# A change to a kernel

A Trainium2 kernel in raw Bass. Each change is traced through the code before it is run; then its result is given, and at the end why.

## The inputs

From the reference program:

~~~python
kernel_name = 'mk_adj_ffn_d4_adj_r2_65ee2d'
~~~

The reference program's inputs, by name, type and shape:

~~~text
x: float32 [16, 512, 128]
adj: float32 [512, 512]
L0_gnn_Wg0: float32 [128, 128]
L0_gnn_bg0: float32 [128]
L0_gnn_Wg1: float32 [128, 128]
L0_gnn_bg1: float32 [128]
L0_gnn_Wih: float32 [4, 512, 128]
L0_gnn_Whh: float32 [4, 512, 128]
L0_gnn_bih: float32 [4, 512]
L0_gnn_bhh: float32 [4, 512]
L0_ffn_Wg: float32 [8, 128]
L0_ffn_bg: float32 [8]
L0_ffn_W1: float32 [8, 512, 128]
L0_ffn_b1: float32 [8, 512]
L0_ffn_W2: float32 [8, 128, 512]
L0_ffn_b2: float32 [8, 128]
L1_gnn_alpha_train: float32 [512]
L1_gnn_w: float32 [128, 128]
L1_gnn_d: float32 [128]
L1_gnn_fc_in_w: float32 [128, 128]
L1_gnn_fc_in_b: float32 [128]
L1_ffn_Wr: float32 [128, 8]
L1_ffn_br: float32 [8]
L1_ffn_W1: float32 [8, 128, 256]
L1_ffn_b1: float32 [8, 256]
L1_ffn_W2: float32 [8, 256, 128]
L1_ffn_b2: float32 [8, 128]
L1_ffn_gamma: float32 [128]
L1_ffn_beta: float32 [128]
L2_gnn_W1: float32 [128, 128]
L2_gnn_b1: float32 [128]
L2_gnn_W2: float32 [128, 128]
L2_gnn_b2: float32 [128]
L2_ffn_Wg: float32 [128, 8]
L2_ffn_bg: float32 [8]
L2_ffn_bias: float32 [8]
L2_ffn_W1: float32 [8, 128, 256]
L2_ffn_b1: float32 [8, 256]
L2_ffn_W2: float32 [8, 256, 128]
L2_ffn_b2: float32 [8, 128]
L3_gnn_W_lin: float32 [128, 128]
L3_gnn_W_val: float32 [128, 128]
L3_gnn_a: float32 [4, 32]
L3_gnn_W_out: float32 [128, 128]
L3_gnn_src: int32 [256]
L3_gnn_dst: int32 [256]
L3_ffn_gamma: float32 [128]
L3_ffn_beta: float32 [128]
L3_ffn_Wr: float32 [128, 8]
L3_ffn_br: float32 [8]
L3_ffn_W1: float32 [8, 128, 256]
L3_ffn_b1: float32 [8, 256]
L3_ffn_W2: float32 [8, 256, 128]
L3_ffn_b2: float32 [8, 128]
~~~

## The kernel

This version passes the check below. Parts that the changes do not touch are left out, as marked.

~~~python
import math
from contextlib import ExitStack
import concourse.bass as bass
import numpy as np
from concourse import mybir
F32 = mybir.dt.float32
BF16 = mybir.dt.bfloat16
ALU = mybir.AluOpType
ACT = mybir.ActivationFunctionType
AX = mybir.AxisListType
P = 128
N = 512
NB = N // P
ds = bass.ds
# ... lines 15 to 30 left out
class Count:
    def __init__(self):
        self.n = 0
    def next(self):
        self.n += 1
        return self.n
    def restart(self):
        self.n = 0
def constants(nc, sb, C):
    C.ident = sb("ident", [P, P])
    C.ones = sb("ones", [P, P])
    C.zero = sb("zero", [P, 1])
    C.lneps = sb("lneps", [P, 1])
# ... lines 44 to 55 left out
def tridiagonalize(nc, C, adj_d, adjT_d, V, G, ER, DR, also):
# ... lines 57 to 59 left out
    with ExitStack() as ctx:
        def sb(name, shape, dt=F32):
            return ctx.enter_context(nc.sbuf_tensor("h_" + name, shape, dt))
        signal = ctx.enter_context(Signals(nc))
        def sem(name):
            return signal("h_" + name)
        A = sb("A", [P, NB, EDGE])
        AT = sb("AT", [P, NB, N])
# ... lines 68 to 101 left out
        ax = ctx.enter_context(nc.psum_tensor("h_ax", [P, NB, 3], F32))
# ... lines 103 to 105 left out
        loaded, made, ch, also_in = sem("loaded"), sem("masks_made"), sem("chain"), sem("also_in")
        root_in, root_out = sem("root_in"), sem("root_out")
        diag_in, row_out, row_sb = sem("diag_in"), sem("row_out"), sem("row_sb")
        ax_out = sem("ax_out")
        part_in, tot_out, dots_out = sem("part_in"), sem("tot_out"), sem("dots_out")
        sums_in, sr_out = sem("sums_in"), sem("sr_out")
        masks_in, scaled_in, scaled_out, kept = sem("masks_in"), sem("scaled_in"), sem("scaled_out"), sem("kept")
# ... lines 113 to 460 left out
def eigenvectors(nc, C, G, ER, DR, V, U, UT, begin):
    NS = 15
    ROUNDS = 4
    CH = 16
    W = NB * NS
    LEAF = 16
    HALF = N // 2
    CHUNKS = HALF // CH
    GRID = 4.0 / (P * W + 1)
    JS = 32
    with ExitStack() as zctx:
# ... lines 472 to 474 left out
        def sem(name):
            return signal("e_" + name)
        made, ch, root_in, root_out = sem("made"), sem("chain"), sem("root_in"), sem("root_out")
        D, E2, ES, t1, pos = keep("D", [P, N]), keep("E2", [P, N]), keep("ES", [P, N]), keep("t1", [P, N]), keep("pos", [P, N])
# ... lines 479 to 483 left out
            def sb(name, shape, dt=F32):
                return fctx.enter_context(nc.sbuf_tensor("e_" + name, shape, dt))
            rad, t2, jrow = sb("rad0", [P, N]), sb("t20", [P, N]), sb("jrow", [P, N])
            stepi = sb("stepi", [P, NB, NS])
            X, u, CNT = sb("X", [P, W]), sb("u", [P, 2, W]), sb("CNT", [P, W])
# ... lines 489 to 786 left out
        with ExitStack() as ctx:
            def sb(name, shape, dt=F32):
                return ctx.enter_context(nc.sbuf_tensor("e_" + name, shape, dt))
# ... lines 790 to 934 left out
            with ExitStack() as sctx:
# ... lines 936 to 938 left out
                ar, va, vb, tt, a2, mh, mx, k1, k2, x1, host, st = [s3(f"w{i}", N // LEAF // 2) for i in range(12)]
                bb, be = s3("bb", N // LEAF // 2), s3("be", N // LEAF // 2)
# ... lines 941 to 1071 left out
        with ExitStack() as ctx:
            def sb(name, shape, dt=F32):
                return ctx.enter_context(nc.sbuf_tensor("q_" + name, shape, dt))
            signal = ctx.enter_context(Signals(nc))
            def sem(name):
                return signal("q_" + name)
            PT = ctx.enter_context(nc.psum_tensor("q_PT", [P, NB, N], F32))
            PG = ctx.enter_context(nc.psum_tensor("q_PG", [P, 4, N], F32))
# ... lines 1080 to 1181 left out
B, S, D, T = 16, 512, 128, 64
# ... lines 1183 to 1186 left out
def load(nc, C, pairs, name="x"):
    with Signals(nc) as signal:
        done = signal(name + "_weights_in")
# ... lines 1190 to 1196 left out
def statistics(nc, C, signal, src, mean, rstd, name, pairs=()):
    with ExitStack() as ctx:
        st = ctx.enter_context(nc.sbuf_tensor(name + "_ln_st", [P, T, 6], F32))
# ... lines 1200 to 1203 left out
        ch, var_in, sd_out = signal(name + "_ln_chain"), signal(name + "_ln_var"), signal(name + "_ln_sd_out")
# ... lines 1205 to 1257 left out
def normalize(nc, dve, ch, done, dst, X, mean, rstd, tile0, n):
    for k in range(n):
        ins = nc.vector.tensor_scalar(dst[:, k, :], X[:, ds(tile0 + k, 1), :].rearrange("p o d -> p (o d)"),
                                      mean[:, ds(tile0 + k, 1)], rstd[:, ds(tile0 + k, 1)], ALU.subtract, ALU.mult)
    return ins
def top2(nc, dve, ch, done, LG, RI, n, rows, W, want_exp):
    V_ = nc.vector
# ... lines 1265 to 1305 left out
class Dense:
# ... lines 1307 to 1309 left out
        self.nc, self.X, self.hs, self.spill = nc, X, hs, spill
        self.slots = B * E * (F // P)
        self.FC = F // P
        def sb(nm, shape, dt=F32):
            return stack.enter_context(nc.sbuf_tensor(f"{name}_{nm}", shape, dt))
        signal = stack.enter_context(Signals(nc))
        def sem(nm):
            return signal(f"{name}_{nm}")
        self.W1, self.W2 = sb("W1", [P, E, F]), sb("W2", [P, E * F // P, D])
        self.b1, self.CB = sb("b1", [P, E * F // P]), sb("CB", [P, T, E])
        self.rows = sb("rows", [P, 2, S])
# ... lines 1321 to 1325 left out
    def front(self, C, w, name):
        nc, X, CB, spill = self.nc, self.X, self.CB, self.spill
        with ExitStack() as ctx:
            def sb(nm, shape, dt=F32):
                return ctx.enter_context(nc.sbuf_tensor(f"{name}_{nm}", shape, dt))
            signal = ctx.enter_context(Signals(nc))
            def sem(nm):
                return signal(f"{name}_{nm}")
            TB = P // E
            Wr, br, RI = sb("Wr", [P, E]), sb("br", [P, E]), sb("RI", [P, E])
            B2 = sb("B2", [P, TB, D])
            mean, rstd = sb("mean", [P, T]), sb("rstd", [P, T])
            XG, xts = sb("XG", [P, 2, GT, D]), sb("xts", [P, 4, S])
            LG, CT = sb("LG", [P, T, E]), sb("CT", [P, T // TB, P])
            W = {k: sb("r_" + k, [P, T])[:, :] for k in ("m", "d", "r", "w1")}
# ... lines 1341 to 1346 left out
            ch, ri_made = sem("ch"), sem("ri_made")
            xg_full, tp_full, xt_full, lg_full = sem("xg_full"), sem("tp_full"), sem("xt_full"), sem("lg_full")
# ... lines 1349 to 1362 left out
            with nc.Block() as block:
# ... lines 1364 to 1371 left out
                def _(dve):
# ... lines 1373 to 1387 left out
                    for k in range(B):
                        dve.wait_ge(b2_out, k + 1)
                        xs = X[:, k * GT:(k + 1) * GT, :].rearrange("p a b -> p (a b)")
# ... lines 1391 to 1405 left out
                def _(pe):
                    for g in range(B + 1):
# ... lines 1408 to 1414 left out
                        if g > 0:
                            pe.wait_ge(xt_full, g)
                            for k in range(GT):
                                at = ((g - 1) * GT + k) * E
# ... lines 1419 to 1426 left out
                    for k in range(B):
                        if k >= 2:
                            pe.wait_ge(b2_added, k - 1)
                        at = k % (TB // GT) * GT
# ... lines 1431 to 1459 left out
    def relu(self, act, s):
        s -= self.FROM_UP
        if 0 <= s < self.slots:
            unit, j = divmod(s, self.FC)
            col = unit % E * self.FC + j
            act.wait_ge(self.h_full, s + 1)
            self.nc.scalar.activation(self.hs[unit % 2][:, j, :], self.hp[s % 3][:, :], ACT.Relu,
                                      bias=self.b1[:, col:col + 1]).then_inc(self.hs_full, 1)
# ... lines 1468 to 1476 left out
def all_experts(nc, C, signal, X, XT, W1, W2, b1, b2, CB, name, F, func):
    NU, UC = E * F // 256, 2
    GT = 4
    with ExitStack() as bctx:
        def sb(nm, shape, dt=F32):
            return bctx.enter_context(nc.sbuf_tensor(f"{name}_{nm}", shape, dt))
        def sem(nm):
            return signal(f"{name}_{nm}")
# ... lines 1485 to 1493 left out
        ch2, warm = sem("ch2"), sem("warm")
        with nc.Block() as block:
            @block.tensor
            def _(pe):
                pe.sem_inc(y_free, 2)
                with pe.Fori(0, B) as g:
                    rows_t = XT[:, ds(g, 1), :].rearrange("p o s -> p (o s)")
                    def up(u):
                        for c in range(UC):
                            col = (u * UC + c) * P
# ... lines 1504 to 1533 left out
            def _(act):
                nc.scalar.activation(CT[:, 0:1], b2[:, 0:1], func).then_inc(warm, 1)
                act.wait_ge(warm, 1)
                with act.Fori(0, B) as g:
                    for u in range(NU):
                        for c in range(UC):
                            act.wait_ge(h_full, 1)
                            act.sem_inc(h_full, -1)
                            nc.scalar.activation(hs[:, u % 2, c, :], hp[:, u % 2, c, :], func,
                                                 bias=b1[:, u * UC + c:u * UC + c + 1]).then_inc(hs_full, 1)
# ... lines 1544 to 1548 left out
            def _(dve):
                V_ = nc.vector
                with dve.Fori(0, B) as g:
# ... lines 1552 to 1570 left out
                    xs = X[:, ds(g * GT, GT), :].rearrange("p a b -> p (a b)")
# ... lines 1572 to 1575 left out
def chosen_experts(nc, C, signal, X, XT, XG, mean, rstd, w, b2, CBT, BS, index, share, YB, name, F, func):
    GT, FC, BUF = 4, F // P, 3
    with ExitStack() as bctx:
        def sb(nm, shape, dt=F32):
            return bctx.enter_context(nc.sbuf_tensor(f"{name}_{nm}", shape, dt))
        def sem(nm):
            return signal(f"{name}_{nm}")
# ... lines 1583 to 1591 left out
        ch2, warm = sem("ch2"), sem("warm")
# ... lines 1593 to 1651 left out
def experts(nc, C, X, w, name, F, func, by_batch=False, affine=False, post=False):
    GT = 4
    with ExitStack() as ctx:
        def sb(nm, shape, dt=F32):
            return ctx.enter_context(nc.sbuf_tensor(f"{name}_{nm}", shape, dt))
        signal = ctx.enter_context(Signals(nc))
        def sem(nm):
            return signal(f"{name}_{nm}")
        if not by_batch:
            W1 = sb("W1", [P, E, F])
            W2 = sb("W2", [P, E * F // P, D])
        b1 = sb("b1", [P, E * F // P])
# ... lines 1664 to 1669 left out
        mean, rstd = sb("mean", [P, T]), sb("rstd", [P, T])
        XG = sb("XG", [P, 2, GT, D])
        xts = sb("xts", [P, 2, S])
        CB = sb("CB", [P, T, E])
        if by_batch:
            FC = F // P
# ... lines 1676 to 1688 left out
        with ExitStack() as actx:
# ... lines 1690 to 1692 left out
            xg_full, xg_free = [sem(f"xg_full{b}") for b in range(2)], [sem(f"xg_free{b}") for b in range(2)]
            tp_full, xt_full = [sem(f"tp_full{b}") for b in range(2)], [sem(f"xt_full{b}") for b in range(2)]
            ch, lg_full = sem("ch"), sem("lg_full")
            with nc.Block() as block:
                @block.vector
                def _(dve):
                    V_ = nc.vector
                    with dve.Fori(0, B // 2) as i:
                        done = Count()
                        for b in range(2):
# ... lines 1703 to 1705 left out
                            if affine:
                                ins.then_inc(ch, 1)
                                dve.wait_ge(ch, done.next())
                                V_.tensor_tensor(XG[:, b], XG[:, b], gm[:, :].unsqueeze(1).broadcast_to([P, GT, D]), ALU.mult).then_inc(ch, 1)
                                dve.wait_ge(ch, done.next())
                                ins = V_.tensor_tensor(XG[:, b], XG[:, b], bt[:, :].unsqueeze(1).broadcast_to([P, GT, D]), ALU.add)
                            ins.then_inc(xg_full[b], 1)
# ... lines 1713 to 1720 left out
                def _(pe):
                    for b in range(2):
                        pe.sem_inc(xg_free[b], 1)
                    with pe.Fori(0, B // 2) as i:
                        for b in range(2):
                            pe.wait_ge(xg_full[b], 1)
                            pe.sem_inc(xg_full[b], -1)
                            for k in range(GT):
                                ins = nc.tensor.transpose(tp[:, b, k * P:(k + 1) * P], XG[:, b, k, :], C.ident[:, :])
                            ins.then_inc(tp_full[b], 1)
                        if not by_batch:
                            for b in range(2):
                                pe.wait_ge(xt_full[b], 1)
                                pe.sem_inc(xt_full[b], -1)
                                for k in range(GT):
                                    ins = nc.tensor.matmul(lp[:, ds((i * 2 + b) * GT * E + k * E, E)], xts[:, b, k * P:(k + 1) * P],
# ... lines 1737 to 1739 left out
                def _(act):
                    with act.Fori(0, B // 2) as i:
                        for b in range(2):
                            act.wait_ge(tp_full[b], 1)
                            act.sem_inc(tp_full[b], -1)
                            ins = nc.scalar.copy(XT[:, ds(i * 2 + b, 1), :].rearrange("p o s -> p (o s)"), tp[:, b, :])
# ... lines 1746 to 1748 left out
            with ExitStack() as rctx:
                rows, n = (B, 1) if by_batch else (P, T)
# ... lines 1751 to 1754 left out
                W = {k: t[0:rows, 0:n] for k, t in tiles.items() if k in ("m", "d", "r", "w1")}
                W |= {k: tiles[k][0:rows, 0:n, :] for k in ("o1", "o2", "l2")}
# ... lines 1757 to 1771 left out
                with nc.Block() as block:
# ... lines 1773 to 1790 left out
                    if by_batch:
                        @block.tensor
                        def _(pe):
# ... lines 1794 to 1798 left out
                            nc.tensor.matmul(pb[0:B, 0:E], C.ones[0:B, 0:B], rw[:, 0, :], start=True, stop=True).then_inc(b_out, 1)
                            pe.wait_ge(b_in, 1)
                            pe.sem_clear(b_in)
                            nc.tensor.matmul(pb[:, 0:2 * P], C.ones[0:B, :], bd[:, :, :, :].rearrange("p c a b -> p (c a b)"),
                                             start=True, stop=True).then_inc(b_out, 1)
                            nc.tensor.transpose(pc8[0:E, 0:B], cbb[:, 0, :], C.ident[0:B, 0:B]).then_inc(b_out, 1)
                    @block.vector
                    def _(dve):
                        V_ = nc.vector
                        done = Count()
# ... lines 1809 to 1813 left out
                        if not by_batch:
                            brb = br[:, :].unsqueeze(1).broadcast_to([P, T, E])
                            V_.tensor_tensor(LG[:, :, :], LG[:, :, :], brb, ALU.add).then_inc(ch, 1)
                            dve.wait_ge(ch, done.next())
                            if "br2" in w:
                                V_.tensor_tensor(LG[:, :, :], LG[:, :, :],
                                                      br2[:, :].unsqueeze(1).broadcast_to([P, T, E]), ALU.add).then_inc(ch, 1)
                                dve.wait_ge(ch, done.next())
                            top2(nc, dve, ch, done, LG[:, :, :], RI, T, P, W, want_exp)
                        else:
                            CAP = float(-(-(B * S * 5) // (4 * E)))
                            def softmax(dst, x):
# ... lines 1826 to 1834 left out
                                V_.tensor_scalar(dst, ex[:, 0, :], c1[:, 2:3], None, ALU.mult).then_inc(ch, 1)
# ... lines 1836 to 1838 left out
                            V_.tensor_scalar(XM[:, :], XM[:, :], 1.0 / S, None, ALU.mult).then_inc(ch, 1)
# ... lines 1840 to 1849 left out
                            V_.tensor_scalar(lb[:, 0, :], pb[0:B, 0:E], float(S), None, ALU.mult).then_inc(ch, 1)
# ... lines 1851 to 1861 left out
                            for c, o in enumerate(("o1", "o2")):
                                V_.tensor_tensor(bd[:, c], bdm[:, :, :], W[o].broadcast_to([B, B, E]), ALU.mult).then_inc(ch, 1)
# ... lines 1864 to 1874 left out
                            for c in range(2):
                                V_.tensor_tensor(pickb[:, c, :, 0:E].rearrange("p b e -> p b e"), chosen[:, c],
                                                 RI[:, :].unsqueeze(1).broadcast_to([P, B, E]), ALU.mult).then_inc(ch, 1)
# ... lines 1878 to 1882 left out
                            for c in range(2):
                                for f in range(FC):
                                    V_.tensor_tensor(pickb[:, c, :, f * E:(f + 1) * E], chosen[:, c],
                                                     b1[:, f::FC].unsqueeze(1).broadcast_to([P, B, E]), ALU.mult).then_inc(ch, 1)
# ... lines 1887 to 1890 left out
                        done.restart()
        if by_batch:
            chosen_experts(nc, C, signal, X, XT, XG, mean, rstd, w, b2, CBT, BS, index, share, YB, name, F, func)
        else:
            all_experts(nc, C, signal, X, XT, W1, W2, b1, b2, CB, name, F, func)
        if post:
            statistics(nc, C, signal, YB, mean, rstd, name + "_post")
            with ExitStack() as pctx:
                ch3 = sem("ch3")
                with nc.Block() as block:
                    @block.vector
                    def _(dve):
                        V_ = nc.vector
                        with dve.Fori(0, B // 4) as i:
                            done = Count()
                            for b in range(4):
                                g, xg = i * 4 + b, XG[:, b % 2]
                                if b >= 2:
                                    dve.wait_ge(ch3, added[b - 2])
                                normalize(nc, dve, ch3, done, xg, YB, mean, rstd, g * GT, GT).then_inc(ch3, 1)
                                dve.wait_ge(ch3, done.next())
                                V_.tensor_tensor(xg, xg, gm[:, :].unsqueeze(1).broadcast_to([P, GT, D]), ALU.mult).then_inc(ch3, 1)
                                dve.wait_ge(ch3, done.next())
                                V_.tensor_tensor(xg, xg, bt[:, :].unsqueeze(1).broadcast_to([P, GT, D]), ALU.add).then_inc(ch3, 1)
                                dve.wait_ge(ch3, done.next())
                                xs = X[:, ds(g * GT, GT), :].rearrange("p a b -> p (a b)")
                                V_.tensor_tensor(xs, xs, flat(xg), ALU.add).then_inc(ch3, 1)
                                added = {**(added if b else {}), b: done.next()}
                            dve.wait_ge(ch3, done.n)
                            dve.sem_clear(ch3)
GT = 4
def diffusion_lstm(nc, C, X, w, adjT_d, name="g0"):
    with ExitStack() as ctx:
        def sb(nm, shape, dt=F32):
            return ctx.enter_context(nc.sbuf_tensor(f"{name}_{nm}", shape, dt))
        signal = ctx.enter_context(Signals(nc))
        def sem(nm):
            return signal(f"{name}_{nm}")
        AT = sb("AT", [P, NB, N])
        W0, W1 = sb("W0", [P, D]), sb("W1", [P, D])
        b0, b1 = sb("b0", [1, D]), sb("b1", [P, D])
        Wih, Whh = sb("Wih", [P, 4, 4 * D]), sb("Whh", [P, 4, 4 * D])
        bih, bhh = sb("bih", [P, 16]), sb("bhh", [P, 16])
        mean, rstd = sb("mean", [P, T]), sb("rstd", [P, T])
        rsum = sb("rsum", [1, N])
# ... lines 1936 to 2113 stand in the diff
        def sb(nm, shape, dt=F32):
            return ctx.enter_context(nc.sbuf_tensor(f"{name}_{nm}", shape, dt))
        signal = ctx.enter_context(Signals(nc))
        def sem(nm):
            return signal(f"{name}_{nm}")
        L1, L1T, L2T = sb("L1", [P, NB, N]), sb("L1T", [P, NB, N]), sb("L2T", [P, NB, N])
        L3, L3T, L6T = sb("L3", [P, NB, N]), sb("L3T", [P, NB, N]), sb("L6T", [P, NB, N])
        al, wT, wTd, dd = sb("al", [P, NB]), sb("wT", [P, D]), sb("wTd", [P, D]), sb("d", [P, 1])
        fcT, fc, fbC = sb("fcT", [P, D]), sb("fc", [P, D]), sb("fbC", [P, 1])
        a16, a78 = sb("a16", [P, NB]), sb("a78", [P, NB])
        R = sb("R", [P, STEPS + 1, D])
        Gm = sb("Gm", [P, STEPS + 1, D])
        Fr = sb("Fr", [1, STEPS + 1, D])
        yrow = sb("yrow", [1, 3, N])
        KC = sb("KC", [P, NB, D])
        mean, rstd = sb("mean", [P, T]), sb("rstd", [P, T])
        statistics(nc, C, signal, X, mean, rstd, name, [(L1[:, :, :], adj_d), (al[:, :], w["alpha"]), (wT[:, :], w["wT"]), (dd[:, :], w["d"]), (fcT[:, :], w["fcT"]),
                  (fc[:, :], w["fc"]), (fbC[:, :], w["bC"])])
        XG = sb("XG", [P, 2, GT, D])
        YT = sb("YT", [P, 2, 3, N])
        UU, VV = sb("UU", [P, NB, D]), sb("VV", [P, NB, D])
        Q = ctx.enter_context(nc.psum_tensor(f"{name}_Q", [P, NB, N], F32))
        TY = ctx.enter_context(nc.psum_tensor(f"{name}_TY", [P, 3, N], F32))
        PR = ctx.enter_context(nc.psum_tensor(f"{name}_PR", [P, N], F32))
        ch, sg = sem("ch"), sem("sg")
        l1_made, l1t_out, l1t_in, l2t_out, l2t_in, l3t_out, l3t_in, l3_out, l3_in, l6t_out, l6t_in = (sem(k) for k in (
            "l1_made", "l1t_out", "l1t_in", "l2t_out", "l2t_in", "l3t_out", "l3t_in", "l3_out", "l3_in", "l6t_out", "l6t_in"))
        wtd_in, r_out, r_in, fr_out, fr_in = sem("wtd_in"), sem("r_out"), sem("r_in"), sem("fr_out"), sem("fr_in")
        row_out, row_in, frow_out = sem("row_out"), sem("row_in"), sem("frow_out")
        with nc.Block() as block:
# ... lines 2144 to 2152 left out
            def _(dve):
                V_ = nc.vector
                done = Count()
                V_.tensor_copy(R[:, 0, :], C.ident[:, :]).then_inc(ch, 1)
# ... lines 2157 to 2165 left out
                for b in range(NB):
# ... lines 2167 to 2169 left out
                    V_.scalar_tensor_tensor(blk, C.ident[:, :], a78[:, b:b + 1], blk, ALU.mult, ALU.add).then_inc(l1_made, 1)
                dve.wait_ge(r_out, 1)
                V_.tensor_scalar(R[:, 1, :], PR[:, 0:D], 1.0 / STEPS, None, ALU.mult).then_inc(r_in, 1)
                for k, (lo, hi) in enumerate(((2, 3), (3, 5), (5, 9))):
# ... lines 2174 to 2190 left out
                for half, (lo, hi) in enumerate(((1, 5), (5, 9))):
# ... lines 2192 to 2209 left out
            def _(pe):
# ... lines 2211 to 2213 left out
                for m in range(NB):
                    for b in range(NB):
                        ins = nc.tensor.transpose(Q[:, m, b * P:(b + 1) * P], L1[:, b, m * P:(m + 1) * P], C.ident[:, :])
# ... lines 2217 to 2235 left out
                for m in range(NB):
                    for b in range(NB):
                        ins = nc.tensor.transpose(Q[:, m, b * P:(b + 1) * P], L3T[:, b, m * P:(m + 1) * P], C.ident[:, :])
# ... lines 2239 to 2253 left out
                for j, MT in ((1, L3T), (2, L6T)):
                    if j == 2:
                        pe.wait_ge(l6t_in, NB)
                    for b in range(NB):
                        ins = nc.tensor.matmul(TY[0:1, j, :], C.ones[:, 0:1], MT[:, b, :], start=(b == 0), stop=(b == NB - 1))
# ... lines 2259 to 2261 left out
        with nc.Block() as block:
            @block.vector
            def _(dve):
                V_ = nc.vector
                done = Count()
                dve.sem_clear(ch)
                normalize(nc, dve, ch, done, XG[:, 0], X, mean, rstd, 0, GT).then_inc(x_full, 1)
                for turn, g in enumerate(range(-1, B)):
                    dve.wait_ge(q_out, turn + 1)
                    V_.tensor_copy(UU[:, :, :], Q[:, :, 2 * D:3 * D]).then_inc(u_in, 1)
                    if g + 2 < B:
                        normalize(nc, dve, ch, done, XG[:, (g + 2) % 2], X, mean, rstd, (g + 2) * GT, GT).then_inc(x_full, 1)
                    xs = X[:, max(g, 0) * GT:(max(g, 0) + 1) * GT, :]
                    if g >= 0:
                        dve.wait_ge(h_free, 1)
                        V_.tensor_tensor(xs, xs, KC[:, :, :], ALU.add).then_inc(ch, 1)
# ... lines 2278 to 2281 left out
                    if g >= 0:
                        dve.wait_ge(ch, done.n)
                        V_.tensor_tensor(xs, xs, Q[:, :, 0:D], ALU.add).then_inc(h_free, 1)
# ... lines 2285 to 2293 left out
            def _(pe):
                for turn, g in enumerate(range(-1, B)):
# ... lines 2296 to 2305 left out
                    if g + 1 < B:
                        pe.wait_ge(x_full, g + 2)
                        for n in range(NB):
                            ins = nc.tensor.transpose(TY[:, 0, n * P:(n + 1) * P], XG[:, (g + 1) % 2, n, :], C.ident[:, :])
                        ins.then_inc(ty_out, 1)
                    def apply(of, col):
                        for n in range(NB):
                            for m in range(NB):
                                ins = nc.tensor.matmul(Q[:, n, col * D:(col + 1) * D], L1T[:, m, n * P:(n + 1) * P], of[:, m, :], start=False,
# ... lines 2315 to 2327 left out
def spectral(nc, C, X, w, name="g2"):
    with ExitStack() as ctx:
        def sb(nm, shape, dt=F32):
            return ctx.enter_context(nc.sbuf_tensor(f"{name}_{nm}", shape, dt))
        signal = ctx.enter_context(Signals(nc))
        def sem(nm):
            return signal(f"{name}_{nm}")
        U, UT = C.U, C.UT
        W1, W2, b1, b2 = sb("W1", [P, D]), sb("W2", [P, D]), sb("b1", [P, 1]), sb("b2", [P, D])
        mean, rstd = sb("mean", [P, T]), sb("rstd", [P, T])
        statistics(nc, C, signal, X, mean, rstd, name, [(W1[:, :], w["W1"]), (W2[:, :], w["W2"]), (b1[:, :], w["b1"]), (b2[:, :], w["b2"].partition_broadcast(P))])
        GB = 4
        XG = sb("XG", [P, GB * GT, D])
        AG, HT = sb("AG", [P, 2, S]), sb("HT", [P, 2, S])
        O = sb("O", [P, GT, GB, D])
        PA = ctx.enter_context(nc.psum_tensor(f"{name}_PA", [P, 2, S], F32))
# ... lines 2344 to 2346 left out
        ch = sem("ch")
        x_full, ag_made, ag_full, h_made, h_full, o_made, o_full = (sem(k) for k in ("x_full", "ag_made", "ag_full", "h_made", "h_full", "o_made", "o_full"))
        y_made, y_free, warm, po_free = sem("y_made"), sem("y_free"), sem("warm"), sem("po_free")
        with nc.Block() as block:
            @block.vector
            def _(dve):
                V_ = nc.vector
                with dve.Fori(0, B // GB) as g:
                    done = Count()
                    normalize(nc, dve, ch, done, XG, X, mean, rstd, g * GB * GT, GB * GT).then_inc(ch, 1)
                    dve.wait_ge(ch, done.next())
                    dve.sem_inc(x_full, 1)
                    for b in range(GB):
                        dve.wait_ge(o_made, 1)
                        dve.sem_inc(o_made, -1)
                        V_.tensor_tensor(O[:, :, b, :], PO[:, b % 2, :, :], b2[:, :].unsqueeze(1).broadcast_to([P, GT, D]), ALU.add).then_inc(ch, 1)
# ... lines 2363 to 2365 left out
                    xs = X[:, ds(g * GB * GT, GB * GT), :].rearrange("p (b n) d -> p n b d", n=GT)
                    for n in range(NB):
                        dve.wait_ge(y_made, 1)
                        dve.sem_inc(y_made, -1)
                        V_.tensor_tensor(xs[:, n, :, :], xs[:, n, :, :], PY[:, n % 2, :, :], ALU.add).then_inc(ch, 1)
# ... lines 2371 to 2419 left out
def attention(nc, C, X, w, adj_d, name="g3"):
    NE, EB, HD, HW = 256, 2, 4, 32
    BH = B * HD
    with ExitStack() as ctx:
        def sb(nm, shape, dt=F32):
            return ctx.enter_context(nc.sbuf_tensor(f"{name}_{nm}", shape, dt))
        signal = ctx.enter_context(Signals(nc))
        def sem(nm):
            return signal(f"{name}_{nm}")
# ... lines 2429 to 2433 left out
        mean, rstd = sb("mean", [P, T]), sb("rstd", [P, T])
# ... lines 2435 to 2447 left out
        ch, made, pe_ok, ln_ok = sem("ch"), sem("made"), sem("pe_ok"), sem("ln_ok")
        XG = sb("XG", [P, 2, GT, D])
# ... lines 2450 to 2526 left out
        with ExitStack() as pctx:
# ... lines 2528 to 2531 left out
            xg_full, g_made, g_full, l_made, l_full, s_made, v_made, lx_full = (
                sem(k) for k in ("xg_full", "g_made", "g_full", "l_made", "l_full", "s_made", "v_made", "lx_full"))
# ... lines 2534 to 2662 left out
        with ExitStack() as pctx:
# ... lines 2664 to 2666 left out
            with nc.Block() as block:
                @block.vector
                def _(dve):
                    V_ = nc.vector
                    with dve.Fori(0, B // 2) as i:
# ... lines 2672 to 2678 left out
                        for b in range(2):
                            dve.wait_ge(po_made, 1)
                            dve.sem_inc(po_made, -1)
                            xs = X[:, ds((i * 2 + b) * GT, GT), :].rearrange("p a b -> p (a b)")
# ... lines 2683 to 2708 left out
def program(nc, d, out):
# ... lines 2710 to 2712 left out
    with ExitStack() as ctx:
        def sb(name, shape, dt=F32):
            return ctx.enter_context(nc.sbuf_tensor(name, shape, dt))
        constants(nc, sb, C)
        C.U, C.UT = sb("U", [P, NB, N]), sb("UT", [P, NB, N])
        X = sb("X", [P, T, D])
        with ExitStack() as ectx:
            V, G, ER, DR = (ectx.enter_context(nc.sbuf_tensor("t_" + k, s, F32)) for k, s in
# ... lines 2721 to 2741 left out
def expert_arrays(W1, b1, W2, b2):
    e, d, f = W1.shape
    return dict(W1=np.ascontiguousarray(W1.transpose(1, 0, 2)),
                W2=np.ascontiguousarray(W2.reshape(e * f // 128, 128, d).transpose(1, 0, 2)),
                b1=np.ascontiguousarray(b1.reshape(e * f // 128, 128).T), b2=np.ascontiguousarray(b2))
# ... lines 2747 to 2788 left out
~~~

## The check

Each version is built for the chip and then run in the instruction-level simulator with its race detector on. The run must end, and the outputs must be finite and agree with the reference within bounds. A version can fail by a data race, a semaphore race, a deadlock, NaN or inf, wrong values, a read of memory that it has not written, or a refusal by the build. The simulator fills memory that was never written with NaN and refuses most reads of bytes that still belong to an earlier tile.

## Change 1, to the kernel above

~~~diff
--- before.py
+++ after.py
@@ -1936,178 +1936,180 @@
         statistics(nc, C, signal, X, mean, rstd, name, [(AT[:, :, :], adjT_d), (W0[:, :], w["W0"]), (W1[:, :], w["W1"]),
                   (b0[:, :], w["b0"].partition_broadcast(1)), (b1[:, :], w["b1"].partition_broadcast(P)),
                   (Wih[:, :, :], w["Wih"]), (Whh[:, :, :], w["Whh"]), (bih[:, :], w["bih"]), (bhh[:, :], w["bhh"])])
-        XG = sb("XG", [P, 2 * GT, D])
-        G, H1, Y1 = sb("G", [P, 2, S]), sb("H1", [P, 2, S]), sb("Y1", [P, 2, S])
-        HL = sb("HL", [P, 2, S])
-        HH, CC = sb("HH", [P, S]), sb("CC", [P, S])
-        gt, tc, ig = sb("gt", [P, 4, S]), sb("tc", [P, S]), sb("ig", [P, S])
-        PAB = ctx.enter_context(nc.psum_tensor(f"{name}_PAB", [P, 4, S], F32))
-        PA, PB = PAB[:, 0:2, :], PAB[:, 2:4, :]
-        PG = ctx.enter_context(nc.psum_tensor(f"{name}_PG", [P, 4, S], F32))
+        XG = [sb(f"XG{st}", [P, 2 * GT, D]) for st in range(2)]
+        G, H1, Y1, HL = ([sb(f"{k}{st}", [P, 2, S]) for st in range(2)] for k in ("G", "H1", "Y1", "HL"))
+        HH, CC, tc, ig = ([sb(f"{k}{st}", [P, S]) for st in range(2)] for k in ("HH", "CC", "tc", "ig"))
+        gt = [sb(f"gt{st}", [P, 4, S]) for st in range(2)]
+        PG = [ctx.enter_context(nc.psum_tensor(f"{name}_PG{st}", [P, 4, S], F32)) for st in range(2)]
         ch = sem("ch")
         with nc.Block() as block:
             @block.tensor
             def _(pe):
                 for s in range(NB):
-                    ins = nc.tensor.matmul(PA[0:1, 0, :], C.ones[:, 0:1], AT[:, s, :], start=(s == 0), stop=(s == NB - 1))
+                    ins = nc.tensor.matmul(PG[0][0:1, 0, :], C.ones[:, 0:1], AT[:, s, :], start=(s == 0), stop=(s == NB - 1))
                 ins.then_inc(ch, 1)
             @block.vector
             def _(dve):
                 dve.wait_ge(ch, 1)
                 dve.sem_clear(ch)
                 done = Count()
-                nc.vector.tensor_copy(rsum[:, :], PA[0:1, 0, :]).then_inc(ch, 1)
+                nc.vector.tensor_copy(rsum[:, :], PG[0][0:1, 0, :]).then_inc(ch, 1)
                 dve.wait_ge(ch, done.next())
                 nc.vector.tensor_tensor(bih[:, :], bih[:, :], bhh[:, :], ALU.add).then_inc(ch, 1)
                 dve.wait_ge(ch, done.next())
                 dve.sem_clear(ch)
                 done.restart()
-        xg_full, ax_full, g_full = sem("xg_full"), sem("ax_full"), sem("g_full")
-        h1_made, h1_full, y_made, y1_full = sem("h1_made"), sem("h1_full"), sem("y_made"), sem("y1_full")
-        h2_made, hl_full = sem("h2_made"), sem("hl_full")
-        gates_made, gates_full, cell_full, tanh_full, hid_full = (sem("gates_made"), sem("gates_full"), sem("cell_full"),
-                                                                  sem("tanh_full"), sem("hid_full"))
-        out_made, x_done, warm = sem("out_made"), sem("x_done"), sem("warm")
+        xg_full, ax_out, g_in = sem("xg_full"), sem("ax_out"), sem("g_in")
+        h1_out, h1_in, y_out, y1_in = sem("h1_out"), sem("h1_in"), sem("y_out"), sem("y1_in")
+        h2_out, hl_in = sem("h2_out"), sem("hl_in")
+        gates_out, gates_in, cell_in, tanh_in, hid_in = (sem("gates_out"), sem("gates_in"), sem("cell_in"),
+                                                         sem("tanh_in"), sem("hid_in"))
+        out_out, x_added, warm = sem("out_out"), sem("x_added"), sem("warm")
         SIG, TANH = ACT.Sigmoid, ACT.Tanh
-        banks = (PG, PAB)
         steps = [(1, 0, S, bb) for bb in range(2)]
         steps += [(p, t, 2 * (S // p), None) for p in (2, 3, 4) for t in range(p)]
-        def windows(p, t, bb):
+        stages = ["ax", "h1", "y", "h2"] + steps + ["out"]
+        order = [(2 * i + st, st, stage) for i in range(B // 4) for stage in stages for st in range(2)]
+        gate_order = lambda t: (0, 2, 3) if t == 0 else (1, 0, 2, 3)
+        gates_at, turn_at, n_gates, n_turns = {}, {}, 0, 0
+        for pair, st, stage in order:
+            if stage in steps:
+                gates_at[pair, stage], turn_at[pair, stage] = n_gates, n_turns
+                n_gates, n_turns = n_gates + len(gate_order(stage[1])), n_turns + 1
+        def windows(st, p, t, bb):
             if bb is not None:
-                return HL[:, bb, :]
+                return HL[st][:, bb, :]
             nw = S // p
-            return HL[:, :, t:t + p * (nw - 1) + 1:p]
+            return HL[st][:, :, t:t + p * (nw - 1) + 1:p]
         with nc.Block() as block:
             @block.vector
             def _(dve):
                 V_ = nc.vector
-                with dve.Fori(0, B // 2) as i:
-                    done = Count()
-                    normalize(nc, dve, ch, done, XG, X, mean, rstd, i * 2 * GT, 2 * GT).then_inc(xg_full, 1)
-                    for bb in range(2):
-                        dve.wait_ge(y_made, 1)
-                        dve.sem_inc(y_made, -1)
-                        V_.tensor_tensor(Y1[:, bb, :].rearrange("p (a b) -> p a b", b=D),
-                                         PA[:, bb, :].rearrange("p (a b) -> p a b", b=D),
-                                         b1[:, :].unsqueeze(1).broadcast_to([P, NB, D]), ALU.add).then_inc(y1_full, 1)
-                    for p, t, n, bb in steps:
+                done, gated = Count(), Count()
+                def rows(pair):
+                    normalize(nc, dve, ch, done, XG[pair % 2], X, mean, rstd, pair * 2 * GT, 2 * GT).then_inc(xg_full, 1)
+                rows(0)
+                rows(1)
+                for pair, st, stage in order:
+                    if stage == "y":
+                        for bb in range(2):
+                            dve.wait_ge(y_out, 2 * pair + bb + 1)
+                            V_.tensor_tensor(Y1[st][:, bb, :].rearrange("p (a b) -> p a b", b=D),
+                                             PG[st][:, bb, :].rearrange("p (a b) -> p a b", b=D),
+                                             b1[:, :].unsqueeze(1).broadcast_to([P, NB, D]), ALU.add).then_inc(y1_in, 1)
+                        if pair + 2 < B // 2:
+                            rows(pair + 2)
+                    elif stage == "out":
+                        for bb in range(2):
+                            dve.wait_ge(out_out, 2 * pair + bb + 1)
+                            at = (2 * pair + bb) * GT
+                            xs = X[:, at:at + GT, :].rearrange("p a b -> p (a b)")
+                            V_.tensor_tensor(xs, xs, PG[st][:, 2 + bb, :], ALU.add).then_inc(x_added, 1)
+                    elif stage in steps:
+                        p, t, n, bb = stage
+                        cc, g, c_new = CC[st][:, 0:n], gt[st], tc[st][:, 0:n]
                         if t:
-                            dve.wait_ge(gates_full, 1)
-                            dve.sem_inc(gates_full, -1)
-                            V_.tensor_tensor(CC[:, 0:n], CC[:, 0:n], gt[:, 1, 0:n], ALU.mult).then_inc(ch, 1)
-                            dve.wait_ge(ch, done.next())
-                        dve.wait_ge(gates_full, 1)
-                        dve.sem_inc(gates_full, -1)
+                            dve.wait_ge(gates_in, gated.next())
+                            V_.tensor_tensor(cc, cc, g[:, 1, 0:n], ALU.mult).then_inc(ch, 1)
+                            kept = done.next()
+                        dve.wait_ge(gates_in, gated.next())
                         if t:
-                            V_.tensor_tensor(ig[:, 0:n], gt[:, 0, 0:n], gt[:, 2, 0:n], ALU.mult).then_inc(ch, 1)
-                            dve.wait_ge(ch, done.next())
-                            V_.tensor_tensor(CC[:, 0:n], CC[:, 0:n], ig[:, 0:n], ALU.add).then_inc(cell_full, 1)
+                            V_.tensor_tensor(ig[st][:, 0:n], g[:, 0, 0:n], g[:, 2, 0:n], ALU.mult).then_inc(ch, 1)
+                            dve.wait_ge(ch, kept)
+                            dve.wait_ge(ch, done.next())
+                            V_.tensor_tensor(cc, cc, ig[st][:, 0:n], ALU.add).then_inc(cell_in, 1)
                         else:
-                            V_.tensor_tensor(CC[:, 0:n], gt[:, 0, 0:n], gt[:, 2, 0:n], ALU.mult).then_inc(cell_full, 1)
-                        dve.wait_ge(tanh_full, 1)
-                        dve.sem_inc(tanh_full, -1)
-                        dst, o, c = HH[:, 0:n], gt[:, 3, 0:n], tc[:, 0:n]
+                            V_.tensor_tensor(cc, g[:, 0, 0:n], g[:, 2, 0:n], ALU.mult).then_inc(cell_in, 1)
+                        dve.wait_ge(tanh_in, turn_at[pair, stage] + 1)
+                        dst, o = HH[st][:, 0:n], g[:, 3, 0:n]
                         if t == p - 1:
-                            dst = windows(p, p - 1, bb)
+                            dst = windows(st, p, p - 1, bb)
                             if bb is None:
-                                o, c = (a.rearrange("p (b n) -> p b n", b=2) for a in (o, c))
-                        V_.tensor_tensor(dst, o, c, ALU.mult).then_inc(hid_full, 1)
-                    for h in range(2):
-                        dve.wait_ge(out_made, 1)
-                        dve.sem_inc(out_made, -1)
-                        xs = X[:, ds(i * 2 * GT + h * GT, GT), :].rearrange("p a b -> p (a b)")
-                        V_.tensor_tensor(xs, xs, PA[:, h, :], ALU.add).then_inc(ch, 1)
-                        dve.wait_ge(ch, done.next())
-                    dve.sem_clear(ch)
-                    done.restart()
-                    dve.sem_inc(x_done, 1)
+                                o, c_new = (a.rearrange("p (b n) -> p b n", b=2) for a in (o, c_new))
+                        V_.tensor_tensor(dst, o, c_new, ALU.mult).then_inc(hid_in, 1)
+                dve.wait_ge(x_added, B)
+                dve.sem_clear(ch)
             @block.tensor
             def _(pe):
-                pe.sem_inc(x_done, 1)
-                with pe.Fori(0, B // 2) as i:
-                    pe.wait_ge(xg_full, 1)
-                    pe.sem_inc(xg_full, -1)
-                    pe.wait_ge(x_done, 1)
-                    pe.sem_inc(x_done, -1)
-                    for bb in range(2):
-                        for s in range(NB):
-                            ins = nc.tensor.matmul(PA[:, bb, :], XG[:, bb * GT + s, :], AT[:, s, :], start=(s == 0), stop=(s == NB - 1))
-                        ins.then_inc(ax_full, 1)
-                    for bb in range(2):
-                        pe.wait_ge(g_full, 1)
-                        pe.sem_inc(g_full, -1)
-                        nc.tensor.matmul(PB[:, bb, :], W0[:, :], G[:, bb, :], start=True, stop=False)
-                        nc.tensor.matmul(PB[:, bb, :], b0[:, :], rsum[:, :], start=False, stop=True).then_inc(h1_made, 1)
-                    for bb in range(2):
-                        pe.wait_ge(h1_full, 1)
-                        pe.sem_inc(h1_full, -1)
-                        for s in range(NB):
-                            ins = nc.tensor.matmul(PA[:, bb, s * P:(s + 1) * P], H1[:, bb, s * P:(s + 1) * P], W1[:, :], start=True, stop=True)
-                        ins.then_inc(y_made, 1)
-                    for bb in range(2):
-                        pe.wait_ge(y1_full, 1)
-                        pe.sem_inc(y1_full, -1)
-                        for s in range(NB):
-                            ins = nc.tensor.matmul(PB[:, bb, :], Y1[:, bb, s * P:(s + 1) * P], AT[:, s, :], start=(s == 0), stop=(s == NB - 1))
-                        ins.then_inc(h2_made, 1)
-                    def input_part(p, t, n, bb):
-                        x = windows(p, t, bb)
-                        for gi in (0, 2, 3) if t == 0 else (1, 0, 2, 3):
-                            out = banks[t % 2][:, gi, 0:n]
+                before = {}
+                for pair, st, stage in order:
+                    bank = PG[st]
+                    if stage == "ax":
+                        pe.wait_ge(xg_full, pair + 1)
+                        for bb in range(2):
+                            for s in range(NB):
+                                ins = nc.tensor.matmul(bank[:, bb, :], XG[st][:, bb * GT + s, :], AT[:, s, :], start=(s == 0), stop=(s == NB - 1))
+                            ins.then_inc(ax_out, 1)
+                    elif stage == "h1":
+                        if pair >= 2:
+                            pe.wait_ge(x_added, 2 * (pair - 1))
+                        for bb in range(2):
+                            pe.wait_ge(g_in, 2 * pair + bb + 1)
+                            nc.tensor.matmul(bank[:, 2 + bb, :], W0[:, :], G[st][:, bb, :], start=True, stop=False)
+                            nc.tensor.matmul(bank[:, 2 + bb, :], b0[:, :], rsum[:, :], start=False, stop=True).then_inc(h1_out, 1)
+                    elif stage == "y":
+                        for bb in range(2):
+                            pe.wait_ge(h1_in, 2 * pair + bb + 1)
+                            for s in range(NB):
+                                ins = nc.tensor.matmul(bank[:, bb, s * P:(s + 1) * P], H1[st][:, bb, s * P:(s + 1) * P], W1[:, :], start=True, stop=True)
+                            ins.then_inc(y_out, 1)
+                    elif stage == "h2":
+                        for bb in range(2):
+                            pe.wait_ge(y1_in, 2 * pair + bb + 1)
+                            for s in range(NB):
+                                ins = nc.tensor.matmul(bank[:, 2 + bb, :], Y1[st][:, bb, s * P:(s + 1) * P], AT[:, s, :], start=(s == 0), stop=(s == NB - 1))
+                            ins.then_inc(h2_out, 1)
+                    elif stage == "out":
+                        pe.wait_ge(hid_in, before[st] + 1)
+                        for bb in range(2):
+                            for s in range(NB):
+                                ins = nc.tensor.transpose(bank[:, 2 + bb, s * P:(s + 1) * P], HL[st][:, bb, s * P:(s + 1) * P], C.ident[:, :])
+                            ins.then_inc(out_out, 1)
+                    else:
+                        p, t, n, bb = stage
+                        if stage == steps[0]:
+                            pe.wait_ge(hl_in, 2 * pair + 2)
+                        elif t == 0:
+                            pe.wait_ge(hid_in, before[st] + 1)
+                        x = windows(st, p, t, bb)
+                        for gi in gate_order(t):
+                            out = bank[:, gi, 0:n]
                             o2 = out if bb is not None else out.rearrange("p (b n) -> p b n", b=2)
                             ins = nc.tensor.matmul(o2, Wih[:, p - 1, gi * D:(gi + 1) * D], x, start=True, stop=(t == 0))
                             if t == 0:
-                                ins.then_inc(gates_made, 1)
-                    for p, t, n, bb in steps:
-                        if (p, t) == (1, 0):
-                            pe.wait_ge(hl_full, 1)
-                            pe.sem_inc(hl_full, -1)
-                        if (p, bb) != (1, 0):
-                            pe.wait_ge(hid_full, 1)
-                            pe.sem_inc(hid_full, -1)
-                        if t == 0:
-                            input_part(p, t, n, bb)
-                        else:
-                            for gi in (1, 0, 2, 3):
-                                nc.tensor.matmul(banks[t % 2][:, gi, 0:n], Whh[:, p - 1, gi * D:(gi + 1) * D], HH[:, 0:n],
-                                                 start=False, stop=True).then_inc(gates_made, 1)
-                        if t + 1 < p:
-                            input_part(p, t + 1, n, bb)
-                    pe.wait_ge(hid_full, 1)
-                    pe.sem_inc(hid_full, -1)
-                    for h in range(2):
-                        for s in range(NB):
-                            ins = nc.tensor.transpose(PA[:, h, s * P:(s + 1) * P], HL[:, h, s * P:(s + 1) * P], C.ident[:, :])
-                        ins.then_inc(out_made, 1)
+                                ins.then_inc(gates_out, 1)
+                        if t:
+                            pe.wait_ge(hid_in, before[st] + 1)
+                            for gi in gate_order(t):
+                                nc.tensor.matmul(bank[:, gi, 0:n], Whh[:, p - 1, gi * D:(gi + 1) * D], HH[st][:, 0:n],
+                                                 start=False, stop=True).then_inc(gates_out, 1)
+                        before[st] = turn_at[pair, stage]
             @block.scalar
             def _(act):
-                nc.scalar.activation(tc[:, 0:1], bih[:, 0:1], SIG).then_inc(warm, 1)
+                nc.scalar.activation(tc[0][:, 0:1], bih[:, 0:1], SIG).then_inc(warm, 1)
                 act.wait_ge(warm, 1)
-                with act.Fori(0, B // 2) as i:
+                for pair, st, stage in order:
+                    bank = PG[st]
                     for bb in range(2):
-                        act.wait_ge(ax_full, 1)
-                        act.sem_inc(ax_full, -1)
-                        nc.scalar.activation(G[:, bb, :], PA[:, bb, :], ACT.Copy).then_inc(g_full, 1)
-                    for bb in range(2):
-                        act.wait_ge(h1_made, 1)
-                        act.sem_inc(h1_made, -1)
-                        nc.scalar.activation(H1[:, bb, :], PB[:, bb, :], ACT.Relu).then_inc(h1_full, 1)
-                    for bb in range(2):
-                        act.wait_ge(h2_made, 1)
-                        act.sem_inc(h2_made, -1)
-                        nc.scalar.activation(HL[:, bb, :], PB[:, bb, :], ACT.Relu).then_inc(hl_full, 1)
-                    for p, t, n, bb in steps:
-                        gates = (0, 2, 3) if t == 0 else (1, 0, 2, 3)
-                        for gi in gates:
-                            act.wait_ge(gates_made, 1)
-                            act.sem_inc(gates_made, -1)
+                        if stage == "ax":
+                            act.wait_ge(ax_out, 2 * pair + bb + 1)
+                            nc.scalar.activation(G[st][:, bb, :], bank[:, bb, :], ACT.Copy).then_inc(g_in, 1)
+                        elif stage == "h1":
+                            act.wait_ge(h1_out, 2 * pair + bb + 1)
+                            nc.scalar.activation(H1[st][:, bb, :], bank[:, 2 + bb, :], ACT.Relu).then_inc(h1_in, 1)
+                        elif stage == "h2":
+                            act.wait_ge(h2_out, 2 * pair + bb + 1)
+                            nc.scalar.activation(HL[st][:, bb, :], bank[:, 2 + bb, :], ACT.Relu).then_inc(hl_in, 1)
+                    if stage in steps:
+                        p, t, n, bb = stage
+                        for k, gi in enumerate(gate_order(t)):
+                            act.wait_ge(gates_out, gates_at[pair, stage] + k + 1)
                             col = (p - 1) * 4 + gi
-                            ins = nc.scalar.activation(gt[:, gi, 0:n], banks[t % 2][:, gi, 0:n], TANH if gi == 2 else SIG, bias=bih[:, col:col + 1])
+                            ins = nc.scalar.activation(gt[st][:, gi, 0:n], bank[:, gi, 0:n], TANH if gi == 2 else SIG, bias=bih[:, col:col + 1])
                             if gi in (1, 2):
-                                ins.then_inc(gates_full, 1)
-                        act.wait_ge(cell_full, 1)
-                        act.sem_inc(cell_full, -1)
-                        nc.scalar.activation(tc[:, 0:n], CC[:, 0:n], TANH).then_inc(tanh_full, 1)
+                                ins.then_inc(gates_in, 1)
+                        act.wait_ge(cell_in, turn_at[pair, stage] + 1)
+                        nc.scalar.activation(tc[st][:, 0:n], CC[st][:, 0:n], TANH).then_inc(tanh_in, 1)
 def ode(nc, C, X, w, adj_d, name="g1"):
     STEPS, STRIDE = 8, 3
     with ExitStack() as ctx:
~~~

### Trace

1. The diff, hunk by hunk.
 - Buffers: `XG`, `G`, `H1`, `Y1`, `HL`, `HH`, `CC`, `tc`, `ig` and `gt` become lists of two, one per stream `st`. `PAB` and `PG` become `PG[0]` and `PG[1]`, `[P, 4, S]` each.
 - Prologue block: the row sum moves from `PA[0:1, 0, :]` to `PG[0][0:1, 0, :]`.
 - Semaphores: renamed, and now counted upward with no decrement.
 - Schedule: `order`, `gate_order`, `gates_at` and `turn_at` are new; `windows` takes `st`.
 - DVE, PE and ACT: the `Fori` loops become unrolled walks over `order`. The `banks[t % 2]` alternation is gone and the waits carry absolute counts.

2. Space. Old tiles were XG 4096 B, four at 4096, four at 2048 and gt 8192, in all 36864 B per partition; the growth is another 36864. With X 32768, U and UT 16384, AT 8192 and Wih and Whh 16384, the printed total is near 153 KB, against about 208 KiB usable. PSUM is 2 x 4 banks of 2 KiB, which is all eight, the same as PAB plus PG. Both fit.

3. Order and counts. `B // 4` = 4, so pairs run 0..7. Stages are ax, h1, y, h2, eleven steps (1,0) twice, then (2,0),(2,1),(3,0..2),(4,0..3), then out. Each stage runs st 0 and then st 1. Turns for i = 0: (1,0,bb0) gets 0 and 1, (1,0,bb1) gets 2 and 3, (2,0) gets 4 and 5, (2,1) gets 6 and 7. Gates: 3+3+7+11+15 = 39 per pair, 312 in all. PE increments `gates_out` in `gate_order`, and ACT waits for `gates_at + k + 1` in that same order, so the counts match.

4. Is `gates_in` counted alike on both sides? ACT increments for `gi in (1, 2)`: one at t = 0, two at t > 0. DVE calls `gated.next()` once at t = 0 and twice at t > 0. They match. Gate 0 precedes gate 2 on ACT's strict FIFO queue, and gate 3 precedes the tanh whose `tanh_in` DVE awaits.

5. DVE chain. At t > 0, `kept` and the next count are both waited on before the add into `cc`, covering both products. `ch` totals 12 per pair, every one waited on, so the final `sem_clear(ch)` follows them.

6. Does `rows(pair + 2)` overwrite `XG[st]` too early? It follows `y_out` for the pair. PE issued the ax matmuls before those, and the skill page on TensorE says matmuls complete in program order. This closes.

7. Banks outside the recurrent steps.
 - h1 writes banks 2 and 3. For pair 2 it waits `x_added >= 2`, which is both outs of pair 0; for pair 7 it waits 12, both outs of pair 5. Correct.
 - y writes banks 0 and 1 after `h1_in`, and ACT's ax copies precede those activations.
 - h2 writes banks 2 and 3 after `y1_in`; ACT's h1 reads were already awaited in y by `h1_in`.
 - The first step waits `hl_in >= 2 * pair + 2`, and banks 0 and 1 were drained by DVE before `y1_in`.
 - out waits `hid_in` for the last step, which lies behind ACT's gate reads.

8. Recurrent steps at t = 0. `elif t == 0: pe.wait_ge(hid_in, before[st] + 1)` comes ahead of the matmuls. For (st 0, (2,0)), `before[0]` = 2 and PE waits `hid_in >= 3`, that is, turn 2 finished. DVE's product for turn 2 followed `tanh_in`, which follows ACT's reads of that bank. Closed for t = 0.

9. Recurrent steps at t > 0. Does anything hold the input part behind ACT's reads of the previous step's gates? For (st 0, (2,1)), turn 6, the first branch is false and `t == 0` is false, so no wait runs. The loop then issues `nc.tensor.matmul(o2, Wih..., x, start=True, stop=(t == 0))` for gi = 1, 0, 2, 3 into `bank[:, gi, 0:n]`, bank = `PG[0]`, n = 512. Only afterwards comes `if t: pe.wait_ge(hid_in, before[st] + 1)`, with `before[0]` = 4, so 5.

10. Bank 1 was not used at t = 0, so gi = 1 is harmless here. Banks 0, 2 and 3 of `PG[0]` hold the sums of (st 0, (2,0)), turn 4, which ACT reads by `nc.scalar.activation(gt[st][:, gi, 0:n], bank[:, gi, 0:n], ...)`. Could an earlier PE wait cover those reads? The one just before is for (st 1, (2,0)), turn 5: `before[1]` = 3, so `hid_in >= 4`, turn 3. ACT's reads for turn 4 come after turn 3's tanh in ACT's order, so turn 3 being finished says nothing of them. No other PE wait lies between.

11. So PE can write `PG[0][:, 0, :]` with `start=True` while ACT reads, or has not yet read, the same bank for turn 4. The old code avoided this by writing t + 1 into `banks[t % 2]` of the other parity; the new code has one bank set per stream.

12. A middle trip: (st 0, (3,2)). PE's last wait, in (st 1, (3,1)), was on the hidden state of (st 1, (3,0)). ACT's reads for (st 0, (3,1)) come after that turn. Here gi = 1 is live also. In the last group, (st 1, (4,3)) follows (st 0, (4,3)), whose wait covers only (st 0, (4,2)); ACT's reads of (st 1, (4,2)) stay unordered. The gap repeats at every t > 0.

13. The skill page on PSUM says a TensorE write and a ScalarE read on one bank and quadrant at once raise a collision and are not arbitrated, so the order has to come from semaphores.

14. Is a cycle possible? Each wait names an item earlier in the common `order`, so no hang appears. Operands are legal: ACT and DVE read PSUM, PE writes it. `tc[0]` is touched by the warm-up under `warm` and later only by ACT until tanh; `HL` and `HH` are written before they are read.

15. Weighing: counts, space and the remaining bank reuse close. The missing order at t > 0 stands on every stream, first between ACT's reads for turn 4 and PE's writes for turn 6. Wrong values could follow from the same fault, but the unordered accesses come first. The forecast is a data race on PSUM.

Verdict before the run: it fails with a data race (chance of passing: 4 in 100).

### Result

The version failed with a data race.

~~~text
PsumBankConflict: PSUM bank conflict (core 0): PE WRITE(g0_PG0) and the earlier Activation READ(g0_PG0) both use PSUM bank 0, partitions 0-31, and nothing orders them: the earlier instruction is Activation instruction #3308 and engine PE is only synchronized with Activation instructions through #3307.
Prior Instruction I-51090 : ACT Activation wait:S[g0_gates_out]>=13 out=[dt.float32@g0_gt0_set:[[2048, 128], [1, 512]]] in=[dt.float32@g0_PG0_set:[[2048, 128], [1, 512]], dt.float32@g0_bih_set+4:[[16, 128], [1, 1]], 1, 0] func=ActivationFunctionType.Sigmoid 
Current Instruction I-50174 :  PE Matmult out=[dt.float32@g0_PG0_set:[[2048, 128], [1, 512]]] in=[dt.float32@g0_HL0_set+1:[[1024, 128], [2, 512]], dt.float32@g0_Wih_set+512:[[2048, 128], [1, 128]]] start_tensor_calc=True stop_tensor_calc=False tile_size=(128, 128) tile_position=(0, 0) 
~~~

## Trying a fix

Steps 9 to 11 find this fault. ACT #3308, waiting `gates_out` >= 13, reads gate 0 of turn 4 in `g0_PG0` bank 0; PE's Wih matmul with `HL0_set+1` belongs to turn 6, step (2,1). PE is synchronized only through #3307.

~~~diff
--- before.py
+++ after.py
@@ -2070,5 +2070,5 @@
                         if stage == steps[0]:
                             pe.wait_ge(hl_in, 2 * pair + 2)
-                        elif t == 0:
+                        else:
                             pe.wait_ge(hid_in, before[st] + 1)
                         x = windows(st, p, t, bb)
~~~

Every step after a pair's first now waits for its stream's previous hidden product before the `Wih` matmuls. That product follows `tanh_in`, hence all ACT gate reads of the bank set. The wait repeated before `Whh` is already met. Its increments need only PE work issued earlier, so no cycle or changed count arises. Space is unchanged. Remaining risk lies in a second fault hidden by the early stop; the other printed reuses close. Chance of passing: 90 in 100.

The patched version passed the check.

The run confirms that ordering the `Wih` matmuls behind `hid_in` removes the reported conflict and that no second fault shows in the simulator; the patched version was not run on a chip. The patch cures the fault but orders more than needed: at t > 0 the input part can no longer overlap the previous step's tanh and DVE's hidden product. A PE wait there for `tanh_in` >= `before[st] + 1` would also follow ACT's gate reads (not run).

## Why change 1 failed

The order that decides the case is the one between ACT's last gate read and the next `start=True` matmul into the same bank set. Before the change, the next input part went to `banks[t % 2]`, the other bank group, whose earlier reads the `hid_full` wait had already covered.

A chip would be exposed too: the Trainium skill's PSUM page says such an overlap raises an error without arbitration, and `start=True` could also replace unread sums (not run).

The trace in hindsight. The forecast before the run of the change was right, and steps 9 to 11 decided it. Two side remarks are loose: in step 1 not every semaphore is renamed, since `xg_full` and `warm` keep their names, and in step 14 some waits, such as ACT's on `gates_out`, name the same item of `order` and not an earlier one, which still makes no cycle. Recounted: 39 gates per pair, 312 in all, and 12 `ch` increments per pair. Step 2's total rests on printed tiles, some allocations being left out; the build evidently got past it. The failing run stopped at its first conflict, so it did not show the later trips of step 12 one by one. The patched version waits ahead of the input part at every t > 0, and its run met no conflict there.

To carry over. When a change folds alternating PSUM banks into one set per stream, check at each matmul into the set, above all at one issued ahead of its step's wait, that an earlier PE wait already covers the other engines' last accesses to that bank.
